# A change to a kernel

A Trainium2 kernel in raw Bass. Each change is traced through the code before it is run; then its result is given, and at the end why.

## The inputs

From the reference program:

~~~python
kernel_name = 'mk_rec_standalone_d1_rec_r8_0dc4d7'
~~~

The reference program's inputs, by name, type and shape:

~~~text
r_x_idx: int32 [2048, 26]
L0_rec_embed_table: float32 [26, 12500, 16]
L0_rec_w1_table: float32 [26, 12500]
L0_rec_w1_bias: float32 [1]
L0_rec_mlp_w1: float32 [416, 400]
L0_rec_mlp_b1: float32 [400]
L0_rec_mlp_w2: float32 [400, 400]
L0_rec_mlp_b2: float32 [400]
L0_rec_mlp_w3: float32 [400, 1]
L0_rec_mlp_b3: float32 [1]
L0_rec_cin_w0: float32 [128, 26, 26]
L0_rec_cin_w1: float32 [128, 128, 26]
L0_rec_cin_w2: float32 [128, 128, 26]
L0_rec_lin_w: float32 [384, 1]
L0_rec_lin_b: float32 [1]
~~~

## The kernel

This version passes the check below. Parts that the changes do not touch are left out, as marked.

~~~python
from contextlib import ExitStack
import numpy as np
import concourse.bass as bass
from concourse import mybir
F32 = mybir.dt.float32
F32R = mybir.dt.float32r
I32 = mybir.dt.int32
ALU = mybir.AluOpType
ACT = mybir.ActivationFunctionType
AX = mybir.AxisListType
P = 128
BANK = 512
QUAD = BANK // P
GROUPS = (9, 9, 8)
LOOKS = 2
LEAD = 2
COLS = 98
WIDE = 26
SHARES = 4
def look_tables():
    rows = np.arange(P)[:, None] + P * np.arange(SHARES)[None, :]
    return rows.astype(np.float32), np.broadcast_to(np.arange(WIDE, dtype=np.float32), (P, WIDE))
def pair_tables(f_all, one, low):
    first = [sum(GROUPS[:g]) for g in range(3)]
    within = [(first[g] + i, first[g] + j) for g in range(3) for i in range(GROUPS[g]) for j in range(i, GROUPS[g])]
    cross = [(first[g] + i, first[h] + j) for g, h in ((0, 1), (0, 2), (1, 2))
             for i in range(GROUPS[g]) for j in range(GROUPS[h])]
    nw = len(within)
    place = {p: n for n, p in enumerate(within)}
    columns = within + [None, ()] + cross
    pick = np.zeros((P, 2, len(columns)), np.float32)
    for e in range(2):
        for c, pair in enumerate(columns):
            if pair is None:
                pick[one, e, c] = 1.0
            else:
                for x in pair:
                    pick[f_all * e + x, e, c] = 1.0
                    pick[low + f_all * e + x, e, c] = 1.0
    to_sq = np.zeros((P, 3, nw), np.float32)
    for g in range(3):
        for i in range(GROUPS[g]):
            for j in range(GROUPS[g]):
                a, b = sorted((first[g] + i, first[g] + j))
                row = i * GROUPS[g] + j
                if a == b:
                    to_sq[row, g, place[a, a]] = 1.0
                else:
                    to_sq[row, g, place[a, b]] = 0.5
                    to_sq[row, g, place[a, a]] = -0.5
                    to_sq[row, g, place[b, b]] = -0.5
    cross_sq = np.zeros((P, 2, nw), np.float32)
    for n, (a, b) in enumerate(cross):
        for x in (a, b):
            cross_sq[n % P, n // P, place[x, x]] = -0.5
    put = np.zeros((P, 2, P), np.float32)
    for e in range(2):
        for x in range(f_all):
            put[x, e, f_all * e + x] = 1.0
            put[x, e, low + f_all * e + x] = 1.0
    fm = np.zeros((P, 5), np.float32)
    for g in range(3):
        n = GROUPS[g]
        fm[0:n * n, g] = 0.5 * (1.0 - np.eye(n)).reshape(-1)
    fm[:, 3] = 1.0
    fm[0:len(cross) - P, 4] = 1.0
    flat = [np.eye(P, dtype=np.float32), to_sq, cross_sq, put, fm, *look_tables()]
    return pick.reshape(P, -1), np.concatenate([x.reshape(P, -1) for x in flat], axis=1)
def deepfm_cin_kernel(nc, x_idx, rows, w1_bias, mlp_w1, mlp_b1, mlp_w2, mlp_b2, mlp_w3, mlp_b3,
                      cin_w0, cin_w1, cin_w2, lin_w, lin_b, out):
    N, F = x_idx.shape
    R = rows.shape[1]
    D = R - 1
    V = rows.shape[0] // F
    K = cin_w0.shape[0]
    H = mlp_w1.shape[1]
    T = N // P
    HALF = F // 2
    N1, N2, N3 = GROUPS
    F2, F3 = N1, N1 + N2
    NW = sum(n * (n + 1) // 2 for n in GROUPS)
    ROW1 = NW
    NROW = NW + 1
    ORD = [N1 * N1, N2 * N2, N3 * N3]
    X12, X13, X23 = N1 * N2, N1 * N3, N2 * N3
    NX_ = X12 + X13 + X23
    WO = [0, ORD[0], ORD[0] + ORD[1]]
    XO = sum(ORD)
    LINO = XO + NX_
    NCOL = LINO + F
    NC = 3
    CK = [NW, P, NX_ - P]
    PICKS = [P, P, NX_ - P]
    NQ = 4
    NU = NQ * NC
    NX = 2
    NPROD = NX + NU
    RING = 3
    C8 = D // 2
    XR = 2 * F
    ONE = XR
    LO = 64
    XK = LO + XR
    HC = H // 4
    LAST = V - COLS * (P - 1)
    YCOL = BANK - T
    assert COLS * P >= V > COLS * (P - 1) and WIDE * SHARES >= COLS and WIDE * R <= YCOL and K * F <= LOOKS * COLS * R
    assert K == P and XR < LO and NROW <= P and D == 16 and N % P == 0 and F == sum(GROUPS) and X12 <= P
    with ExitStack() as ctx:
        def sb(name, shape, dt=F32):
            return ctx.enter_context(nc.sbuf_tensor(name, shape, dt))
        def psum(name):
            return ctx.enter_context(nc.psum_tensor(name, [P, BANK], F32))
        def sem(name):
            return ctx.enter_context(nc.semaphore(name))
        pick_np, tables_np = pair_tables(F, ONE, LO)
        pick_dram = nc.inline_tensor(pick_np, name="pick_table").ap()
        tables_dram = nc.inline_tensor(tables_np, name="weight_tables").ap()
        idx_raw = sb("idx_raw", [P, T, F], I32)
# ... lines 120 to 123 left out
        EMB = 6
        emb = [sb(f"emb{t}", [P, F, R]) for t in range(EMB)]
        by_pos = sb("by_pos", [P, D, F])
        xt = [sb(f"xt{b}", [P, C8, P], F32R) for b in range(2)]
        x32 = [sb(f"x32_{b}", [XK, 4, P]) for b in range(2)]
        z_hi = sb("z_hi", [P, NC, BANK], F32R)
        z_lo = sb("z_lo", [P, NC, BANK], F32R)
        left = sb("left", [P, 2, BANK])
        acc = [sb(f"acc{q}", [P, BANK]) for q in range(2)]
        prod_sum = sb("prod_sum", [P, BANK])
        tri = sb("tri", [XK, BANK])
        pick = sb("pick", [P, 2, P + NX_], F32R)
        tables = sb("tables", [P, tables_np.shape[1]])
        o = P
        ident = tables[:, 0:P]
        to_sq = tables[:, o:o + 3 * NW].rearrange("p (g w) -> p g w", g=3)
        o += 3 * NW
        cross_sq = tables[:, o:o + 2 * NW].rearrange("p (c w) -> p c w", c=2)
        o += 2 * NW
        put = tables[:, o:o + 2 * P].rearrange("p (e r) -> p e r", e=2)
        o += 2 * P
        fm = tables[:, o:o + 5]
        o += 5
        share_row = tables[:, o:o + SHARES]
        o += SHARES
        place = tables[:, o:o + WIDE]
        w0 = sb("w0", [P, F, F])
        LW = COLS * R
# ... lines 152 to 174 left out
        yl = sb("yl", [F, 2 * NX_])
        t_moved = sb("t_moved", [X12, 2, N3])
        t_part = sb("t_part", [X12, N3])
        t_pad = sb("t_pad", [X12, F])
        w2_space = w2[:].rearrange("p k f -> p (k f)")
        moved = w2_space[:, 0:3 * NCOL].rearrange("p (g c) -> p g c", g=3)
        total = w2_space[:, 3 * NCOL:6 * NCOL].rearrange("p (g c) -> p g c", g=3)
        by_row = sb("by_row", [P, 6, P])
        zlin = sb("zlin", [F, P])
        zw_hi = sb("zw_hi", [P, NC, P], F32R)
        zw_lo = sb("zw_lo", [P, NC, P], F32R)
        zl_hi = sb("zl_hi", [P, 2, P], F32R)
        zl_lo = sb("zl_lo", [P, 2, P], F32R)
        zt_hi = sb("zt_hi", [P, 2, LO + XR + LO], F32R)
        zt_lo = sb("zt_lo", [P, 2, LO + XR + LO], F32R)
        m1_raw = sb("m1_raw", [P, C8, H])
# ... lines 191 to 208 left out
        y12_dram = nc.dram_tensor("y12_scratch", (X12, NX_), F32).ap()
        y13_dram = nc.dram_tensor("y13_scratch", (X13, X13 + X23), F32).ap()
        y23_dram = nc.dram_tensor("y23_scratch", (X23, X23), F32).ap()
        yl_dram = nc.dram_tensor("yl_scratch", (F, 2 * NX_), F32).ap()
        ps_s = [psum(f"ps_s{c}") for c in range(RING)]
        ps_t = psum("ps_t")
        ps_q = [psum("ps_q0"), psum("ps_q1")]
# ... lines 216 to 219 left out
        m1_zeroed, const_ready, moved_zeroed = sem("m1_zeroed"), sem("const_ready"), sem("moved_zeroed")
# ... lines 221 to 225 left out
        y_copied, y_stored, y_moved = sem("y_copied"), sem("y_stored"), sem("y_moved")
        t_step, total_ready = sem("t_step"), sem("total_ready")
        by_row_done, by_row_copied = sem("by_row_done"), sem("by_row_copied")
        za_done, zlin_done, zlin_copied, zl_done = sem("za_done"), sem("zlin_done"), sem("zlin_copied"), sem("zl_done")
        zw_hi_ready, zw_lo_ready = sem("zw_hi_ready"), sem("zw_lo_ready")
        zl_hi_ready, zl_lo_ready = sem("zl_hi_ready"), sem("zl_lo_ready")
        zt_hi_ready, zt_lo_ready = sem("zt_hi_ready"), sem("zt_lo_ready")
        m1_hi_ready, m2_hi_ready = sem("m1_hi_ready"), sem("m2_hi_ready")
        m1_lo_ready, m2_lo_ready, bias_ready = sem("m1_lo_ready"), sem("m2_lo_ready"), sem("bias_ready")
# ... lines 235 to 241 left out
        hi_ready = sem("hi_ready")
# ... lines 243 to 249 left out
        def x_no(t, h):
            return NPROD * t + h
        def s_no(t, u):
            return NPROD * t + NX + u
        def looks(t):
            return LOOKS if LEAD <= t < T else 0
        def look_no(t, i):
            return LOOKS * (t - LEAD) + i
        KEYS = {3: 0, 7: 1}
        ROWS = {5: 0, 9: 1}
        PICKED = {7: 0, 11: 1}
        def joined(t):
            return 0 < t < T - 1
        CONSTS = 17
        MOVES = N1 + N1 + N2 + N1 + N3 + N2 + 6 + 2
        block = ctx.enter_context(nc.Block())
        @block.sync
        def _(sp):
# ... lines 268 to 272 left out
            sp.dma_start(w0[:], cin_w0).then_inc(w0_in, 16)
            sp.dma_start(tables[:], tables_dram).then_inc(tables_in, 16)
            sp.dma_start(pick[:].rearrange("p e c -> p (e c)").bitcast(F32), pick_dram).then_inc(pick_in, 16)
            sp.wait_ge(m1_zeroed, 1)
            by_pair = mlp_w1.rearrange("(c k) h -> k c h", k=XR)
# ... lines 278 to 289 left out
            def move(g, col, n_b, n_d, n_c, src, offset, st_a, st_c, st_b):
                n_a = GROUPS[g]
                for a in range(n_a):
                    sp.dma_start(moved[a * n_c:(a + 1) * n_c, g, col:col + n_b * n_d].rearrange("c (b d) -> c b d", d=n_d),
                                 bass.AP(src.tensor, src.offset + offset + a * st_a, [[st_c, n_c], [st_b, n_b], [1, n_d]])
                                 ).then_inc(y_moved, 16)
            W = NX_
# ... lines 297 to 299 left out
            W = X13 + X23
            move(0, WO[2], N3, N3, N1, y13_dram, 0, N3 * W, N3, W)
            move(2, XO, N1, N2, N3, y13_dram, X13, W, N2, N3 * W)
            W = X23
            move(1, WO[2], N3, N3, N2, y23_dram, 0, N3 * W, N3, W)
            W, S = 2 * NX_, NX_
            def move_lin(g, col, n, row, offset, st_a):
                n_a = GROUPS[g]
                sp.dma_start(moved[0:n_a * n_a, g, LINO + col:LINO + col + n],
                             bass.AP(yl_dram.tensor, yl_dram.offset + row * W + offset,
                                     [[st_a, n_a], [W, n_a], [1, n]])).then_inc(y_moved, 16)
# ... lines 311 to 324 left out
        def _(pool):
            pool.iota(row_base[:], pattern=[[V, F]], base=0, channel_multiplier=0).then_inc(base_ready, 1)
            for t in range(T):
                if t < 2:
                    pool.wait_ge(ix_ready, t + 1)
                if t >= EMB:
                    pool.wait_ge(by_pos_ready, 2 * (t - EMB + 1))
                    pool.wait_ge(row_sums, t - EMB + 1)
                for f in range(F - looks(t)):
                    pool.indirect_dma_start(emb[t % EMB][:, f, :], None, rows,
                                            bass.IndirectOffsetOnAxis(row_ix[:, t, f:f + 1], 0)
                                            ).then_inc(gathered[t], 16)
        def within(mat, g, width):
            n, s = GROUPS[g], sum(GROUPS[:g])
            base = mat
            return bass.AP(base.tensor, base.offset + s * width + s, [list(base.ap)[0], [width, n], [1, n]])
        def across(mat, g, h, width, swapped=False):
            n, m = GROUPS[g], GROUPS[h]
            s, r = sum(GROUPS[:g]), sum(GROUPS[:h])
            off, st = (r * width + s, [[1, n], [width, m]]) if swapped else (s * width + r, [[width, n], [1, m]])
            return bass.AP(mat.tensor, mat.offset + off, [list(mat.ap)[0]] + st)
        ACROSS = ((0, 1, 0, X12), (0, 2, X12, X13), (1, 2, X12 + X13, X23))
        @block.scalar
        def _(act):
# ... lines 349 to 363 left out
            def copy_by_position(t):
                act.wait_ge(gathered[t], 16 * (F - looks(t)))
                if looks(t):
                    act.wait_ge(looked, look_no(t, LOOKS))
                for h in range(2):
                    act.activation(by_pos[:, 8 * h:8 * h + 8, :],
                                   emb[t % EMB][:, :, 8 * h:8 * h + 8].rearrange("p f d -> p d f"),
                                   ACT.Copy).then_inc(by_pos_ready, 1)
            def x_high(t, h):
                act.wait_ge(filled, x_no(t, h) + 1)
                ps = ps_s[x_no(t, h) % RING][0:XR, :].rearrange("p (c n) -> p c n", c=4)
                act.activation(x32[t % 2][LO * h:LO * h + XR], ps, ACT.Copy)
                act.activation(xt[t % 2][0:XR, 4 * h:4 * h + 4, :], ps, ACT.Copy).then_inc(hi_ready, 1)
            def square(t, u):
                q, c = divmod(u, NC)
                ps, k = ps_s[s_no(t, u) % RING], (NROW, CK[1], CK[2])[c]
                act.wait_ge(filled, s_no(t, u) + 1)
                act.activation(z_hi[0:k, c, :], ps[0:k, :], ACT.Square)
                if c == 0:
                    if NQ * t + q >= 2:
                        act.wait_ge(prod_ready, NQ * t + q - 1)
                    act.activation(left[0:k, q % 2, :], ps[0:k, :], ACT.Square)
                act.activation(ps[0:k, :], ps[0:k, :], ACT.Square).then_inc(hi_ready, 1)
            def hidden1(t):
                act.wait_ge(h1_done, t + 1)
                act.activation(h1[:], ps_mlp[:, 0:H], ACT.Relu).then_inc(h1_ready, 1)
            def hidden1_high(t):
                act.wait_ge(h1t_done, t + 1)
                act.activation(h1t_hi[0:HC], ps_mlp[0:HC, :].rearrange("p (c n) -> p c n", c=4),
                               ACT.Copy).then_inc(h1t_hi_ready, 1)
            def tile(t):
                for u in range(NC, NU):
                    if u == NU - 1 and joined(t + 1):
                        copy_by_position(t + 1)
                    square(t, u)
                    if u == 5:
                        hidden1(t)
                    if u == 7:
                        hidden1_high(t)
                    if u == 9:
                        act.activation(first_all[:], emb[t % EMB][:, :, D], ACT.Copy,
                                       accum_out=first[:, t:t + 1]).then_inc(row_sums, 1)
            def start_tile(t):
                if not joined(t):
                    copy_by_position(t)
                x_high(t, 0)
                x_high(t, 1)
                for u in range(NC):
                    square(t, u)
# ... lines 413 to 436 left out
            act.wait_ge(m1_in, 16 * 3)
            act.activation(m1_hi[0:XK], m1_raw[0:XK], ACT.Copy).then_inc(m1_hi_ready, 1)
            act.wait_ge(m2_in, 16 * 2)
            act.activation(m2_hi[0:HC, 0:3, :], m2_raw[0:HC, 0:3, :], ACT.Copy).then_inc(m2_hi_ready, 1)
            act.activation(m2_hi[0:HC + 1, 3, :], m2_raw[0:HC + 1, 3, :], ACT.Copy).then_inc(m2_hi_ready, 1)
            for i in range(LOOKS):
                act.wait_ge(look_in[i], 32)
                act.activation(look_hi[i][:], look_raw[i][:], ACT.Copy).then_inc(look_hi_ready, 1)
            act.wait_ge(by_row_done, 1)
            for n, k in enumerate(ORD + [F, P, NX_ - P]):
                w = NW if n == 3 else NROW
                act.activation(by_row[0:k, n, 0:w], ps_q[n // 4][0:k, n % 4 * P:n % 4 * P + w],
                               ACT.Copy).then_inc(by_row_copied, 1)
            for c in (1, 2):
                act.activation(zw_hi[0:CK[c], c, 0:NROW], ps_q[1][0:CK[c], (c - 1) * P:(c - 1) * P + NROW], ACT.Copy,
                               scale=0.5).then_inc(zw_hi_ready, 1)
            act.wait_ge(t_step, 2)
            act.wait_ge(const_ready, CONSTS)
            for e in range(2):
                c = LO + F * e + F3
                act.activation(zt_hi[0:X12, e, c:c + N3], t_pad[:, F3:F], ACT.Copy, scale=0.5).then_inc(zt_hi_ready, 1)
            act.wait_ge(zlin_done, 1)
            act.activation(zlin[:, 0:NW], ps_q[0][0:F, 0:NW], ACT.Copy).then_inc(zlin_copied, 1)
            act.wait_ge(za_done, 1)
            act.activation(zw_hi[0:NW, 0, 0:NROW], ps_t[0:NW, 0:NROW], ACT.Copy).then_inc(zw_hi_ready, 1)
            act.wait_ge(zl_done, 1)
            act.activation(zl_hi[:], ps_q[0][:, 2 * P:4 * P].rearrange("p (e l) -> p e l", e=2),
                           ACT.Copy).then_inc(zl_hi_ready, 1)
            for t in range(T):
                tile(t)
                if t + 1 < T:
                    start_tile(t + 1)
        @block.vector
        def _(dve):
            dve.wait_ge(base_ready, 1)
            for n, ts in enumerate((slice(0, 1), slice(1, T))):
                dve.wait_ge(idx_in if n else idx0_in, 16)
                dve.tensor_scalar(idx_wrap[:, ts], idx_raw[:, ts], 0.0, float(V), ALU.is_lt,
                                  ALU.mult).then_inc(ix_step, 1)
                dve.wait_ge(ix_step, 2 * n + 1)
                dve.scalar_tensor_tensor(idx_sum[:, ts], idx_raw[:, ts], float(V - 1), idx_wrap[:, ts], ALU.min,
                                         ALU.add).then_inc(ix_step, 1)
                dve.wait_ge(ix_step, 2 * n + 2)
                dve.scalar_tensor_tensor(row_ix[:, ts], idx_sum[:, ts], 0.0,
                                         row_base[:].unsqueeze(1).to_broadcast([P, ts.stop - ts.start, F]),
                                         ALU.max, ALU.add).then_inc(ix_ready, 1)
            dve.memset(m1_raw[32:LO], 0.0).then_inc(m1_zeroed, 1)
            dve.memset(ones[:], 1.0).then_inc(const_ready, 1)
            for b in range(2):
                dve.memset(xt[b][32:LO].bitcast(F32), 1.0).then_inc(const_ready, 1)
                dve.memset(xt[b][96:P].bitcast(F32), 0.0).then_inc(const_ready, 1)
                dve.memset(x32[b][32:LO], 0.0).then_inc(const_ready, 1)
            dve.memset(h1t_hi[96:HC + 1, 3, :].bitcast(F32), 1.0).then_inc(const_ready, 1)
            dve.memset(zl_lo[LO:P].bitcast(F32), 0.0).then_inc(const_ready, 1)
            for r in (32, LO):
                dve.memset(m1_lo[r:r + 32].bitcast(F32), 0.0).then_inc(const_ready, 1)
            dve.memset(t_pad[:], 0.0).then_inc(const_ready, 1)
            dve.memset(zlin[:], 0.0).then_inc(const_ready, 1)
            dve.memset(zw_hi[:].bitcast(F32), 0.0).then_inc(const_ready, 1)
            dve.memset(zw_lo[:].bitcast(F32), 0.0).then_inc(const_ready, 1)
            dve.memset(zt_hi[:].bitcast(F32), 0.0).then_inc(const_ready, 1)
            dve.memset(zt_lo[:].bitcast(F32), 0.0).then_inc(const_ready, 1)
            MAGIC = 12582912.0
            look_base = row_base[:, F - LOOKS:F].unsqueeze(1).to_broadcast([P, T, LOOKS])
            dve.wait_ge(ix_ready, 2)
            dve.tensor_tensor(look_v[:], row_ix[:, :, F - LOOKS:F], look_base, ALU.subtract).then_inc(look_step, 1)
            dve.wait_ge(look_step, 1)
            dve.tensor_scalar(look_step1[:], look_v[:], 1.0 / COLS, (0.5 - COLS / 2) / COLS, ALU.mult,
                              ALU.add).then_inc(look_step, 1)
            dve.wait_ge(look_step, 2)
            dve.tensor_scalar(look_step2[:], look_step1[:], MAGIC, None, ALU.add).then_inc(look_step, 1)
            dve.wait_ge(look_step, 3)
            dve.tensor_scalar(look_row[:], look_step2[:], -MAGIC, None, ALU.add).then_inc(look_step, 1)
# ... lines 510 to 532 left out
            def x_low(t, h):
                dve.wait_ge(hi_ready, x_no(t, h) + 1)
                dve.tensor_tensor(xt[t % 2][LO:XK, 4 * h:4 * h + 4, :],
                                  ps_s[x_no(t, h) % RING][0:XR, :].rearrange("p (c n) -> p c n", c=4),
                                  xt[t % 2][0:XR, 4 * h:4 * h + 4, :].bitcast(F32),
                                  ALU.subtract).then_inc(lo_ready, 1)
            def z_low(t, u):
                k = CK[u % NC]
                dve.wait_ge(hi_ready, s_no(t, u) + 1)
                dve.tensor_tensor(z_lo[0:k, u % NC, :], ps_s[s_no(t, u) % RING][0:k, :],
                                  z_hi[0:k, u % NC, :].bitcast(F32), ALU.subtract).then_inc(lo_ready, 1)
            def times_left(t, q):
                dve.wait_ge(quad_done, NQ * t + q + 1)
                ps = ps_q[q % 2][0:NROW, :]
                dve.tensor_tensor(ps if q else acc[0][0:NROW, :], ps, left[0:NROW, q % 2, :],
                                  ALU.mult).then_inc(prod_ready, 1)
                if q == 0:
                    dve.nop().then_inc(q_bank_free, 1)
            def sum_of(q):
                return acc[q % 2] if q < NQ - 1 else prod_sum
            def add_product(t, q):
                dve.wait_ge(prod_ready, NQ * t + q + 1)
                if q == 3:
                    dve.wait_ge(q_bank_free, NQ * t + q)
                    if t:
                        dve.wait_ge(y_done, t)
                dve.tensor_tensor(sum_of(q)[0:NROW, :], ps_q[q % 2][0:NROW, :], acc[(q - 1) % 2][0:NROW, :],
                                  ALU.add).then_inc(q_bank_free, 1)
            def times_third(t):
                dve.wait_ge(third_done, t + 1)
                if t:
                    dve.wait_ge(y_done, t)
                dve.tensor_tensor(tri[:], ps_t[0:XK, :], x32[t % 2][:].rearrange("p c n -> p (c n)"),
                                  ALU.mult).then_inc(tri_prod, 1)
            def hidden1_low(t):
                dve.wait_ge(h1t_hi_ready, t + 1)
                dve.tensor_tensor(h1t_lo[0:HC], ps_mlp[0:HC, :].rearrange("p (c n) -> p c n", c=4),
                                  h1t_hi[0:HC].bitcast(F32), ALU.subtract).then_inc(h1t_lo_ready, 1)
            def hidden2(t):
                dve.wait_ge(h2_done, t + 1)
                dve.scalar_tensor_tensor(h2w3[:], ps_mlp[:, 0:H], 0.0, w3_all[:], ALU.max, ALU.mult,
                                         accum_out=mlp_out[:, t:t + 1]).then_inc(mlp_done, 1)
            def tile(t):
                for u in range(NC, NU):
                    q = u // NC - 1
                    if u % NC == 2:
                        times_left(t, q)
                    z_low(t, u)
                    if u % NC == 2 and q:
                        add_product(t, q)
                    if u == 7:
                        hidden1_low(t)
                    if looks(t + LEAD):
                        if u in PICKED:
                            pick_row(t + LEAD, PICKED[u])
                        if u - 2 in KEYS:
                            keys_to_one_hot(t + LEAD, KEYS[u - 2])
# ... lines 590 to 607 left out
            def keys_to_one_hot(t, i):
                dve.wait_ge(keys_out, look_no(t, i) + 1)
                dve.tensor_tensor(one_hot[:], ps_y[:, 0:P].unsqueeze(1).to_broadcast([P, SHARES, P]),
                                  share_row.unsqueeze(2).to_broadcast([P, SHARES, P]),
                                  ALU.is_equal).then_inc(one_hot_ready, 1)
# ... lines 613 to 637 left out
            for part2, cs in ((slice(0, HC), slice(0, 3)), (slice(0, HC + 1), slice(3, 4))):
                dve.tensor_tensor(m2_lo[part2, cs, :], m2_raw[part2, cs, :], m2_hi[part2, cs, :].bitcast(F32),
                                  ALU.subtract).then_inc(m2_lo_ready, 1)
            for i in range(LOOKS):
                dve.wait_ge(look_hi_ready, i + 1)
                dve.tensor_tensor(look_lo[i][:], look_raw[i][:], look_hi[i][:].bitcast(F32),
                                  ALU.subtract).then_inc(look_lo_ready, 1)
            dve.wait_ge(s_blocks, 1)
            dve.wait_ge(y_moved, 16 * MOVES)
            for g, ps in enumerate((ps_q[0], ps_q[1], ps_t)):
                dve.tensor_tensor(total[0:ORD[g], g, :], ps[0:ORD[g], 0:NCOL], moved[0:ORD[g], g, :],
                                  ALU.add).then_inc(total_ready, 1)
            dve.tensor_tensor(t_part[:], ps_y[0:X12, BANK - N3:BANK], t_moved[:, 0, :], ALU.add).then_inc(t_step, 1)
            dve.wait_ge(t_step, 1)
            dve.wait_ge(const_ready, CONSTS)
            dve.tensor_tensor(t_pad[:, F3:F], t_part[:], t_moved[:, 1, :], ALU.add).then_inc(t_step, 1)
            dve.wait_ge(zw_hi_ready, 2)
            for c in (1, 2):
                dve.scalar_tensor_tensor(zw_lo[0:CK[c], c, 0:NROW], ps_q[1][0:CK[c], (c - 1) * P:(c - 1) * P + NROW], 0.5,
                                         zw_hi[0:CK[c], c, 0:NROW].bitcast(F32), ALU.mult,
                                         ALU.subtract).then_inc(zw_lo_ready, 1)
            for e in range(2):
                c = LO + F * e + F3
                dve.wait_ge(zt_hi_ready, e + 1)
                dve.scalar_tensor_tensor(zt_lo[0:X12, e, c:c + N3], t_pad[:, F3:F], 0.5,
                                         zt_hi[0:X12, e, c:c + N3].bitcast(F32), ALU.mult,
                                         ALU.subtract).then_inc(zt_lo_ready, 1)
            dve.wait_ge(zw_hi_ready, 3)
            dve.tensor_tensor(zw_lo[0:NW, 0, 0:NROW], ps_t[0:NW, 0:NROW], zw_hi[0:NW, 0, 0:NROW].bitcast(F32),
                              ALU.subtract).then_inc(zw_lo_ready, 1)
            dve.wait_ge(zl_hi_ready, 1)
            dve.tensor_tensor(zl_lo[0:LO], ps_q[0][0:LO, 2 * P:4 * P].rearrange("p (e l) -> p e l", e=2),
                              zl_hi[0:LO].bitcast(F32), ALU.subtract).then_inc(zl_lo_ready, 1)
            for t in range(T):
                tile(t)
                if t + 1 < T:
# ... lines 674 to 678 left out
            dve.scalar_tensor_tensor(partial[:], mlp_out[:], bias[:, 0:1], first[:], ALU.add,
                                     ALU.add).then_inc(partial_ready, 1)
            times_third(T - 1)
            times_left(T - 1, NQ - 1)
# ... lines 683 to 687 left out
        def _(pe):
# ... lines 689 to 702 left out
            def swapped(mat, c, n, m):
                return mat[:, c:c + n * m].rearrange("p (a b) -> p b a", b=m)
# ... lines 705 to 726 left out
            def ring_bank(k):
                if k >= RING:
                    pe.wait_ge(lo_ready, k - RING + 1)
                return ps_s[k % RING]
            def x_half(t, h):
                ps = ring_bank(x_no(t, h))
                pe.wait_ge(by_pos_ready, 2 * t + h + 1)
                for c in range(4):
                    d = 2 * (4 * h + c)
                    mm = pe.transpose(ps[0:XR, c * P:(c + 1) * P],
                                      by_pos[:, d:d + 2, :].rearrange("p d f -> p (d f)"), ident)
                mm.then_inc(filled, 1)
            def picked(t, u):
                q, c = divmod(u, NC)
                h, e = divmod(q, 2)
                ps = ring_bank(s_no(t, u))
                if c == 0:
                    pe.wait_ge(lo_ready, x_no(t, h) + 1)
                pe.matmul(ps[0:PICKS[c], :], pick[:, e, c * P:c * P + PICKS[c]], xt[t % 2][:, 4 * h:4 * h + 4, :],
                          start=True, stop=True).then_inc(filled, 1)
            def main(t, u):
                q, c = divmod(u, NC)
                h, e = divmod(q, 2)
                g, k = NQ * t + q, CK[c]
                ps = ps_q[q % 2][0:NROW, :]
                if c == 0:
                    if g >= 2:
                        pe.wait_ge(q_bank_free, g - 1)
                    x = xt[t % 2]
                    pe.matmul(ps, zl_hi[:, e, 0:NROW], x[:, 4 * h:4 * h + 4, :], start=True, stop=False)
                    pe.matmul(ps, zl_lo[:, e, 0:NROW], x[:, 4 * h:4 * h + 4, :], start=False, stop=False)
                pe.wait_ge(lo_ready, s_no(t, u) + 1)
                hi_x, lo_x = z_hi[0:k, c, :], z_lo[0:k, c, :]
                hi_w, lo_w = zw_hi[0:k, c, 0:NROW], zw_lo[0:k, c, 0:NROW]
                pe.matmul(ps, hi_w, lo_x, start=False, stop=False)
                pe.matmul(ps, lo_w, hi_x, start=False, stop=False)
                mm = pe.matmul(ps, hi_w, hi_x, start=False, stop=(c == NC - 1))
                if c == 1:
                    if q == 0 and t:
                        pe.wait_ge(tri_prod, t)
                    w = slice(LO * (1 - h), LO * (1 - h) + XK)
                    pe.matmul(ps_t[0:XK, :], zt_hi[:, e, w], lo_x, start=(q == 0), stop=False)
                    pe.matmul(ps_t[0:XK, :], zt_lo[:, e, w], hi_x, start=False, stop=False)
                    mt = pe.matmul(ps_t[0:XK, :], zt_hi[:, e, w], hi_x, start=False, stop=(q == NQ - 1))
                    if q == NQ - 1:
                        mt.then_inc(third_done, 1)
                if c == NC - 1:
                    mm.then_inc(quad_done, 1)
            def sum_products(t):
                pe.wait_ge(tri_prod, t + 1)
                if looks(LEAD + min(t, T - 1 - LEAD)):
                    pe.wait_ge(looked, look_no(LEAD + min(t, T - 1 - LEAD), LOOKS))
                for j in range(QUAD):
                    pe.matmul(ps_y[:, YCOL + t:YCOL + t + 1], tri[:, j * P:(j + 1) * P], ones[0:XK, :],
                              start=(j == 0), stop=False)
                pe.wait_ge(q_bank_free, NQ * (t + 1))
                for j in range(QUAD):
                    mm = pe.matmul(ps_y[:, YCOL + t:YCOL + t + 1], prod_sum[0:NROW, j * P:(j + 1) * P], ones[0:NROW, :],
                                   start=False, stop=(j == QUAD - 1))
                mm.then_inc(y_done, 1)
            def hidden1(t):
                if t == 0:
                    pe.wait_ge(m1_hi_ready, 1)
                    pe.wait_ge(m1_lo_ready, 1)
                if t:
                    pe.wait_ge(mlp_done, t)
                x = xt[t % 2]
                pe.wait_ge(lo_ready, x_no(t, 1) + 1)
                for c in range(C8):
                    pe.matmul(ps_mlp[:, 0:H], x[0:XK, c, :], m1_hi[0:XK, c, :], start=(c == 0), stop=False)
                for c in range(C8):
                    mm = pe.matmul(ps_mlp[:, 0:H], x[0:96, c, :], m1_lo[0:96, c, :], start=False, stop=(c == C8 - 1))
                mm.then_inc(h1_done, 1)
            def hidden1_transposed(t):
                pe.wait_ge(h1_ready, t + 1)
                for c in range(4):
                    mm = pe.transpose(ps_mlp[0:HC, c * P:(c + 1) * P], h1[:, c * HC:(c + 1) * HC], ident)
                mm.then_inc(h1t_done, 1)
            def hidden2(t):
                if t == 0:
                    pe.wait_ge(m2_hi_ready, 2)
                    pe.wait_ge(m2_lo_ready, 2)
                pe.wait_ge(h1t_lo_ready, t + 1)
                for c in range(4):
                    kb = HC + (c == 3)
                    pe.matmul(ps_mlp[:, 0:H], h1t_lo[0:HC, c, :], m2_hi[0:HC, c, :], start=(c == 0), stop=False)
                    pe.matmul(ps_mlp[:, 0:H], h1t_hi[0:kb, c, :], m2_lo[0:kb, c, :], start=False, stop=False)
                    mm = pe.matmul(ps_mlp[:, 0:H], h1t_hi[0:kb, c, :], m2_hi[0:kb, c, :], start=False, stop=(c == 3))
                mm.then_inc(h2_done, 1)
            def keys(t, i):
                n = look_no(t, i)
                if n == 0:
                    pe.wait_ge(look_step, 10)
                if n:
                    pe.wait_ge(looked, n)
                pe.matmul(ps_y[:, 0:P], look_key[:, t, i:i + 1].to_broadcast([P, P]), ident,
                          start=True, stop=True).then_inc(keys_out, 1)
            def look_rows(t, i):
                n = look_no(t, i)
                if n < LOOKS:
                    pe.wait_ge(look_lo_ready, i + 1)
                pe.wait_ge(one_hot_ready, n + 1)
                for j in range(SHARES):
                    ws = slice(j * WIDE * R, min((j + 1) * WIDE, COLS) * R)
                    o = ps_y[:, 0:ws.stop - ws.start]
                    pe.matmul(o, one_hot[:, j, :], look_hi[i][:, ws], start=(j == 0), stop=False)
                    mm = pe.matmul(o, one_hot[:, j, :], look_lo[i][:, ws], start=False, stop=(j == SHARES - 1))
                mm.then_inc(rows_out, 1)
# ... lines 835 to 843 left out
            for n, col, k in blocks:
                o = ps_q[n // 4][0:k, n % 4 * P:(n % 4 + 1) * P]
                for g in range(3):
                    mm = pe.matmul(o[:, 0:NW], total[0:ORD[g], g, col:col + k], to_sq[0:ORD[g], g, :],
                                   start=(g == 0), stop=(g == 2))
                if n != 3:
                    j = n if n < 3 else n - 1
                    pe.matmul(o[:, ROW1:NROW], ap_[:, col:col + k], lin[:, 0:1], start=True, stop=False)
                    mm = pe.matmul(o[:, ROW1:NROW], ident[0:k, 0:k], fm[0:k, j:j + 1], start=False, stop=True)
            mm.then_inc(by_row_done, 1)
            pe.wait_ge(by_row_copied, 6)
            pe.wait_ge(t_step, 2)
            pe.matmul(ps_q[0][0:F, 0:NW], ident[0:F, 0:F], by_row[0:F, 3, 0:NW], start=True, stop=False)
            pe.matmul(ps_q[0][0:F, 0:NW], t_pad[:], cross_sq[0:X12, 0, :], start=False, stop=True).then_inc(zlin_done, 1)
            za = ps_t[0:NW, 0:NROW]
            for g in range(3):
                pe.matmul(za, to_sq[0:ORD[g], g, :], by_row[0:ORD[g], g, 0:NROW], start=(g == 0), stop=False)
            pe.matmul(za, cross_sq[:, 0, :], by_row[:, 4, 0:NROW], start=False, stop=False)
            pe.matmul(za, cross_sq[0:NX_ - P, 1, :], by_row[0:NX_ - P, 5, 0:NROW], start=False,
                      stop=True).then_inc(za_done, 1)
            pe.wait_ge(zlin_copied, 1)
            for e in range(2):
                mm = pe.matmul(ps_q[0][:, (2 + e) * P:(3 + e) * P], put[0:F, e, :], zlin[:], start=True, stop=True)
            mm.then_inc(zl_done, 1)
            pe.wait_ge(zw_lo_ready, 3)
            pe.wait_ge(zl_lo_ready, 1)
            pe.wait_ge(zt_lo_ready, 2)
            for t in range(T):
                after = t + 1 if t + 1 < T else None
# ... lines 873 to 908 left out
def kernel(**inputs):
# ... lines 910 to 923 left out
    args = [nc.dram_tensor(k, a.shape, mybir.dt.from_np(a.dtype), kind="ExternalInput").ap() for k, a in arrays.items()]
    out = nc.dram_tensor("out", (arrays["x_idx"].shape[0], 1), F32, kind="ExternalOutput").ap()
# ... lines 926 to 928 left out
~~~

## The check

Each version is built for the chip and then run in the instruction-level simulator with its race detector on. The run must end, and the outputs must be finite and agree with the reference within bounds. A version can fail by a data race, a semaphore race, a deadlock, NaN or inf, wrong values, a read of memory that it has not written, or a refusal by the build. The simulator fills memory that was never written with NaN and refuses most reads of bytes that still belong to an earlier tile.

## Change 1, to the kernel above

~~~diff
--- before.py
+++ after.py
@@ -20,14 +20,14 @@
 def look_tables():
     rows = np.arange(P)[:, None] + P * np.arange(SHARES)[None, :]
     return rows.astype(np.float32), np.broadcast_to(np.arange(WIDE, dtype=np.float32), (P, WIDE))
-def pair_tables(f_all, one, low):
+def pair_tables(f_all, one, low, lin_row):
     first = [sum(GROUPS[:g]) for g in range(3)]
     within = [(first[g] + i, first[g] + j) for g in range(3) for i in range(GROUPS[g]) for j in range(i, GROUPS[g])]
     cross = [(first[g] + i, first[h] + j) for g, h in ((0, 1), (0, 2), (1, 2))
              for i in range(GROUPS[g]) for j in range(GROUPS[h])]
     nw = len(within)
     place = {p: n for n, p in enumerate(within)}
-    columns = within + [None, ()] + cross
+    columns = within + [None, cross[-1]] + cross[:-1] + [(x,) for x in range(f_all)]
     pick = np.zeros((P, 2, len(columns)), np.float32)
     for e in range(2):
         for c, pair in enumerate(columns):
@@ -37,7 +37,7 @@
                 for x in pair:
                     pick[f_all * e + x, e, c] = 1.0
                     pick[low + f_all * e + x, e, c] = 1.0
-    to_sq = np.zeros((P, 3, nw), np.float32)
+    to_sq = np.zeros((P, 3, P), np.float32)
     for g in range(3):
         for i in range(GROUPS[g]):
             for j in range(GROUPS[g]):
@@ -49,15 +49,14 @@
                     to_sq[row, g, place[a, b]] = 0.5
                     to_sq[row, g, place[a, a]] = -0.5
                     to_sq[row, g, place[b, b]] = -0.5
-    cross_sq = np.zeros((P, 2, nw), np.float32)
+    cross_sq = np.zeros((P, 2, P), np.float32)
     for n, (a, b) in enumerate(cross):
         for x in (a, b):
             cross_sq[n % P, n // P, place[x, x]] = -0.5
-    put = np.zeros((P, 2, P), np.float32)
-    for e in range(2):
-        for x in range(f_all):
-            put[x, e, f_all * e + x] = 1.0
-            put[x, e, low + f_all * e + x] = 1.0
+    cross_sq[(len(cross) - 1) % P, 1, P - 1] = 0.5
+    put = np.zeros((P, lin_row + f_all), np.float32)
+    for x in range(f_all):
+        put[x, lin_row + x] = 1.0
     fm = np.zeros((P, 5), np.float32)
     for g in range(3):
         n = GROUPS[g]
@@ -89,8 +88,8 @@
     LINO = XO + NX_
     NCOL = LINO + F
     NC = 3
-    CK = [NW, P, NX_ - P]
-    PICKS = [P, P, NX_ - P]
+    LIN = 96
+    CK = [P, P, LIN + F]
     NQ = 4
     NU = NQ * NC
     NX = 2
@@ -105,7 +104,7 @@
     LAST = V - COLS * (P - 1)
     YCOL = BANK - T
     assert COLS * P >= V > COLS * (P - 1) and WIDE * SHARES >= COLS and WIDE * R <= YCOL and K * F <= LOOKS * COLS * R
-    assert K == P and XR < LO and NROW <= P and D == 16 and N % P == 0 and F == sum(GROUPS) and X12 <= P
+    assert K == P and XR < LO and NROW < P and NX_ - P - 1 == LIN and D == 16 and N % P == 0 and F == sum(GROUPS) and X12 <= P
     with ExitStack() as ctx:
         def sb(name, shape, dt=F32):
             return ctx.enter_context(nc.sbuf_tensor(name, shape, dt))
@@ -113,7 +112,7 @@
             return ctx.enter_context(nc.psum_tensor(name, [P, BANK], F32))
         def sem(name):
             return ctx.enter_context(nc.semaphore(name))
-        pick_np, tables_np = pair_tables(F, ONE, LO)
+        pick_np, tables_np = pair_tables(F, ONE, LO, LIN)
         pick_dram = nc.inline_tensor(pick_np, name="pick_table").ap()
         tables_dram = nc.inline_tensor(tables_np, name="weight_tables").ap()
         idx_raw = sb("idx_raw", [P, T, F], I32)
@@ -132,16 +131,16 @@
         acc = [sb(f"acc{q}", [P, BANK]) for q in range(2)]
         prod_sum = sb("prod_sum", [P, BANK])
         tri = sb("tri", [XK, BANK])
-        pick = sb("pick", [P, 2, P + NX_], F32R)
+        pick = sb("pick", [P, 2, sum(CK)], F32R)
         tables = sb("tables", [P, tables_np.shape[1]])
         o = P
         ident = tables[:, 0:P]
-        to_sq = tables[:, o:o + 3 * NW].rearrange("p (g w) -> p g w", g=3)
-        o += 3 * NW
-        cross_sq = tables[:, o:o + 2 * NW].rearrange("p (c w) -> p c w", c=2)
-        o += 2 * NW
-        put = tables[:, o:o + 2 * P].rearrange("p (e r) -> p e r", e=2)
+        to_sq = tables[:, o:o + 3 * P].rearrange("p (g w) -> p g w", g=3)
+        o += 3 * P
+        cross_sq = tables[:, o:o + 2 * P].rearrange("p (c w) -> p c w", c=2)
         o += 2 * P
+        put = tables[:, o:o + LIN + F]
+        o += LIN + F
         fm = tables[:, o:o + 5]
         o += 5
         share_row = tables[:, o:o + SHARES]
@@ -175,16 +174,13 @@
         yl = sb("yl", [F, 2 * NX_])
         t_moved = sb("t_moved", [X12, 2, N3])
         t_part = sb("t_part", [X12, N3])
-        t_pad = sb("t_pad", [X12, F])
+        t_pad = sb("t_pad", [X12, LIN + F])
         w2_space = w2[:].rearrange("p k f -> p (k f)")
         moved = w2_space[:, 0:3 * NCOL].rearrange("p (g c) -> p g c", g=3)
         total = w2_space[:, 3 * NCOL:6 * NCOL].rearrange("p (g c) -> p g c", g=3)
         by_row = sb("by_row", [P, 6, P])
-        zlin = sb("zlin", [F, P])
         zw_hi = sb("zw_hi", [P, NC, P], F32R)
         zw_lo = sb("zw_lo", [P, NC, P], F32R)
-        zl_hi = sb("zl_hi", [P, 2, P], F32R)
-        zl_lo = sb("zl_lo", [P, 2, P], F32R)
         zt_hi = sb("zt_hi", [P, 2, LO + XR + LO], F32R)
         zt_lo = sb("zt_lo", [P, 2, LO + XR + LO], F32R)
         m1_raw = sb("m1_raw", [P, C8, H])
@@ -226,9 +222,8 @@
         y_copied, y_stored, y_moved = sem("y_copied"), sem("y_stored"), sem("y_moved")
         t_step, total_ready = sem("t_step"), sem("total_ready")
         by_row_done, by_row_copied = sem("by_row_done"), sem("by_row_copied")
-        za_done, zlin_done, zlin_copied, zl_done = sem("za_done"), sem("zlin_done"), sem("zlin_copied"), sem("zl_done")
+        za_done, zlin_done = sem("za_done"), sem("zlin_done")
         zw_hi_ready, zw_lo_ready = sem("zw_hi_ready"), sem("zw_lo_ready")
-        zl_hi_ready, zl_lo_ready = sem("zl_hi_ready"), sem("zl_lo_ready")
         zt_hi_ready, zt_lo_ready = sem("zt_hi_ready"), sem("zt_lo_ready")
         m1_hi_ready, m2_hi_ready = sem("m1_hi_ready"), sem("m2_hi_ready")
         m1_lo_ready, m2_lo_ready, bias_ready = sem("m1_lo_ready"), sem("m2_lo_ready"), sem("bias_ready")
@@ -260,7 +255,7 @@
         PICKED = {7: 0, 11: 1}
         def joined(t):
             return 0 < t < T - 1
-        CONSTS = 17
+        CONSTS = 15
         MOVES = N1 + N1 + N2 + N1 + N3 + N2 + 6 + 2
         block = ctx.enter_context(nc.Block())
         @block.sync
@@ -376,9 +371,11 @@
                 act.activation(xt[t % 2][0:XR, 4 * h:4 * h + 4, :], ps, ACT.Copy).then_inc(hi_ready, 1)
             def square(t, u):
                 q, c = divmod(u, NC)
-                ps, k = ps_s[s_no(t, u) % RING], (NROW, CK[1], CK[2])[c]
+                ps, k = ps_s[s_no(t, u) % RING], (P, P, LIN)[c]
                 act.wait_ge(filled, s_no(t, u) + 1)
                 act.activation(z_hi[0:k, c, :], ps[0:k, :], ACT.Square)
+                if c == 2:
+                    act.activation(z_hi[LIN:LIN + F, c, :], ps[LIN:LIN + F, :], ACT.Copy)
                 if c == 0:
                     if NQ * t + q >= 2:
                         act.wait_ge(prod_ready, NQ * t + q - 1)
@@ -447,21 +444,18 @@
                 w = NW if n == 3 else NROW
                 act.activation(by_row[0:k, n, 0:w], ps_q[n // 4][0:k, n % 4 * P:n % 4 * P + w],
                                ACT.Copy).then_inc(by_row_copied, 1)
-            for c in (1, 2):
-                act.activation(zw_hi[0:CK[c], c, 0:NROW], ps_q[1][0:CK[c], (c - 1) * P:(c - 1) * P + NROW], ACT.Copy,
+            for c, k in ((1, P), (2, LIN)):
+                act.activation(zw_hi[0:k, c, 0:NROW], ps_q[1][0:k, (c - 1) * P:(c - 1) * P + NROW], ACT.Copy,
                                scale=0.5).then_inc(zw_hi_ready, 1)
             act.wait_ge(t_step, 2)
             act.wait_ge(const_ready, CONSTS)
             for e in range(2):
                 c = LO + F * e + F3
-                act.activation(zt_hi[0:X12, e, c:c + N3], t_pad[:, F3:F], ACT.Copy, scale=0.5).then_inc(zt_hi_ready, 1)
+                act.activation(zt_hi[0:X12, e, c:c + N3], t_pad[:, LIN + F3:LIN + F], ACT.Copy, scale=0.5).then_inc(zt_hi_ready, 1)
             act.wait_ge(zlin_done, 1)
-            act.activation(zlin[:, 0:NW], ps_q[0][0:F, 0:NW], ACT.Copy).then_inc(zlin_copied, 1)
+            act.activation(zw_hi[LIN:LIN + F, 2, 0:NW], ps_q[0][LIN:LIN + F, 0:NW], ACT.Copy).then_inc(zw_hi_ready, 1)
             act.wait_ge(za_done, 1)
-            act.activation(zw_hi[0:NW, 0, 0:NROW], ps_t[0:NW, 0:NROW], ACT.Copy).then_inc(zw_hi_ready, 1)
-            act.wait_ge(zl_done, 1)
-            act.activation(zl_hi[:], ps_q[0][:, 2 * P:4 * P].rearrange("p (e l) -> p e l", e=2),
-                           ACT.Copy).then_inc(zl_hi_ready, 1)
+            act.activation(zw_hi[:, 0, 0:NROW], ps_t[:, 0:NROW], ACT.Copy).then_inc(zw_hi_ready, 1)
             for t in range(T):
                 tile(t)
                 if t + 1 < T:
@@ -487,11 +481,9 @@
                 dve.memset(xt[b][96:P].bitcast(F32), 0.0).then_inc(const_ready, 1)
                 dve.memset(x32[b][32:LO], 0.0).then_inc(const_ready, 1)
             dve.memset(h1t_hi[96:HC + 1, 3, :].bitcast(F32), 1.0).then_inc(const_ready, 1)
-            dve.memset(zl_lo[LO:P].bitcast(F32), 0.0).then_inc(const_ready, 1)
             for r in (32, LO):
                 dve.memset(m1_lo[r:r + 32].bitcast(F32), 0.0).then_inc(const_ready, 1)
             dve.memset(t_pad[:], 0.0).then_inc(const_ready, 1)
-            dve.memset(zlin[:], 0.0).then_inc(const_ready, 1)
             dve.memset(zw_hi[:].bitcast(F32), 0.0).then_inc(const_ready, 1)
             dve.memset(zw_lo[:].bitcast(F32), 0.0).then_inc(const_ready, 1)
             dve.memset(zt_hi[:].bitcast(F32), 0.0).then_inc(const_ready, 1)
@@ -650,24 +642,24 @@
             dve.tensor_tensor(t_part[:], ps_y[0:X12, BANK - N3:BANK], t_moved[:, 0, :], ALU.add).then_inc(t_step, 1)
             dve.wait_ge(t_step, 1)
             dve.wait_ge(const_ready, CONSTS)
-            dve.tensor_tensor(t_pad[:, F3:F], t_part[:], t_moved[:, 1, :], ALU.add).then_inc(t_step, 1)
+            dve.tensor_tensor(t_pad[:, LIN + F3:LIN + F], t_part[:], t_moved[:, 1, :], ALU.add).then_inc(t_step, 1)
             dve.wait_ge(zw_hi_ready, 2)
-            for c in (1, 2):
-                dve.scalar_tensor_tensor(zw_lo[0:CK[c], c, 0:NROW], ps_q[1][0:CK[c], (c - 1) * P:(c - 1) * P + NROW], 0.5,
-                                         zw_hi[0:CK[c], c, 0:NROW].bitcast(F32), ALU.mult,
+            for c, k in ((1, P), (2, LIN)):
+                dve.scalar_tensor_tensor(zw_lo[0:k, c, 0:NROW], ps_q[1][0:k, (c - 1) * P:(c - 1) * P + NROW], 0.5,
+                                         zw_hi[0:k, c, 0:NROW].bitcast(F32), ALU.mult,
                                          ALU.subtract).then_inc(zw_lo_ready, 1)
             for e in range(2):
                 c = LO + F * e + F3
                 dve.wait_ge(zt_hi_ready, e + 1)
-                dve.scalar_tensor_tensor(zt_lo[0:X12, e, c:c + N3], t_pad[:, F3:F], 0.5,
+                dve.scalar_tensor_tensor(zt_lo[0:X12, e, c:c + N3], t_pad[:, LIN + F3:LIN + F], 0.5,
                                          zt_hi[0:X12, e, c:c + N3].bitcast(F32), ALU.mult,
                                          ALU.subtract).then_inc(zt_lo_ready, 1)
             dve.wait_ge(zw_hi_ready, 3)
-            dve.tensor_tensor(zw_lo[0:NW, 0, 0:NROW], ps_t[0:NW, 0:NROW], zw_hi[0:NW, 0, 0:NROW].bitcast(F32),
+            dve.tensor_tensor(zw_lo[LIN:LIN + F, 2, 0:NW], ps_q[0][LIN:LIN + F, 0:NW],
+                              zw_hi[LIN:LIN + F, 2, 0:NW].bitcast(F32), ALU.subtract).then_inc(zw_lo_ready, 1)
+            dve.wait_ge(zw_hi_ready, 4)
+            dve.tensor_tensor(zw_lo[:, 0, 0:NROW], ps_t[:, 0:NROW], zw_hi[:, 0, 0:NROW].bitcast(F32),
                               ALU.subtract).then_inc(zw_lo_ready, 1)
-            dve.wait_ge(zl_hi_ready, 1)
-            dve.tensor_tensor(zl_lo[0:LO], ps_q[0][0:LO, 2 * P:4 * P].rearrange("p (e l) -> p e l", e=2),
-                              zl_hi[0:LO].bitcast(F32), ALU.subtract).then_inc(zl_lo_ready, 1)
             for t in range(T):
                 tile(t)
                 if t + 1 < T:
@@ -742,7 +734,7 @@
                 ps = ring_bank(s_no(t, u))
                 if c == 0:
                     pe.wait_ge(lo_ready, x_no(t, h) + 1)
-                pe.matmul(ps[0:PICKS[c], :], pick[:, e, c * P:c * P + PICKS[c]], xt[t % 2][:, 4 * h:4 * h + 4, :],
+                pe.matmul(ps[0:CK[c], :], pick[:, e, c * P:c * P + CK[c]], xt[t % 2][:, 4 * h:4 * h + 4, :],
                           start=True, stop=True).then_inc(filled, 1)
             def main(t, u):
                 q, c = divmod(u, NC)
@@ -752,13 +744,10 @@
                 if c == 0:
                     if g >= 2:
                         pe.wait_ge(q_bank_free, g - 1)
-                    x = xt[t % 2]
-                    pe.matmul(ps, zl_hi[:, e, 0:NROW], x[:, 4 * h:4 * h + 4, :], start=True, stop=False)
-                    pe.matmul(ps, zl_lo[:, e, 0:NROW], x[:, 4 * h:4 * h + 4, :], start=False, stop=False)
                 pe.wait_ge(lo_ready, s_no(t, u) + 1)
                 hi_x, lo_x = z_hi[0:k, c, :], z_lo[0:k, c, :]
                 hi_w, lo_w = zw_hi[0:k, c, 0:NROW], zw_lo[0:k, c, 0:NROW]
-                pe.matmul(ps, hi_w, lo_x, start=False, stop=False)
+                pe.matmul(ps, hi_w, lo_x, start=(c == 0), stop=False)
                 pe.matmul(ps, lo_w, hi_x, start=False, stop=False)
                 mm = pe.matmul(ps, hi_w, hi_x, start=False, stop=(c == NC - 1))
                 if c == 1:
@@ -844,7 +833,7 @@
             for n, col, k in blocks:
                 o = ps_q[n // 4][0:k, n % 4 * P:(n % 4 + 1) * P]
                 for g in range(3):
-                    mm = pe.matmul(o[:, 0:NW], total[0:ORD[g], g, col:col + k], to_sq[0:ORD[g], g, :],
+                    mm = pe.matmul(o[:, 0:NW], total[0:ORD[g], g, col:col + k], to_sq[0:ORD[g], g, 0:NW],
                                    start=(g == 0), stop=(g == 2))
                 if n != 3:
                     j = n if n < 3 else n - 1
@@ -853,20 +842,16 @@
             mm.then_inc(by_row_done, 1)
             pe.wait_ge(by_row_copied, 6)
             pe.wait_ge(t_step, 2)
-            pe.matmul(ps_q[0][0:F, 0:NW], ident[0:F, 0:F], by_row[0:F, 3, 0:NW], start=True, stop=False)
-            pe.matmul(ps_q[0][0:F, 0:NW], t_pad[:], cross_sq[0:X12, 0, :], start=False, stop=True).then_inc(zlin_done, 1)
-            za = ps_t[0:NW, 0:NROW]
+            zlin = ps_q[0][0:LIN + F, 0:NW]
+            pe.matmul(zlin, put[0:F, :], by_row[0:F, 3, 0:NW], start=True, stop=False)
+            pe.matmul(zlin, t_pad[:], cross_sq[0:X12, 0, 0:NW], start=False, stop=True).then_inc(zlin_done, 1)
+            za = ps_t[:, 0:NROW]
             for g in range(3):
                 pe.matmul(za, to_sq[0:ORD[g], g, :], by_row[0:ORD[g], g, 0:NROW], start=(g == 0), stop=False)
             pe.matmul(za, cross_sq[:, 0, :], by_row[:, 4, 0:NROW], start=False, stop=False)
             pe.matmul(za, cross_sq[0:NX_ - P, 1, :], by_row[0:NX_ - P, 5, 0:NROW], start=False,
                       stop=True).then_inc(za_done, 1)
-            pe.wait_ge(zlin_copied, 1)
-            for e in range(2):
-                mm = pe.matmul(ps_q[0][:, (2 + e) * P:(3 + e) * P], put[0:F, e, :], zlin[:], start=True, stop=True)
-            mm.then_inc(zl_done, 1)
-            pe.wait_ge(zw_lo_ready, 3)
-            pe.wait_ge(zl_lo_ready, 1)
+            pe.wait_ge(zw_lo_ready, 4)
             pe.wait_ge(zt_lo_ready, 2)
             for t in range(T):
                 after = t + 1 if t + 1 < T else None
~~~

### Trace

1. Hunks in order.
 - `pair_tables`: new argument; `columns` reordered and extended; `to_sq` and `cross_sq` P wide; `cross_sq[(len(cross) - 1) % P, 1, P - 1] = 0.5`; `put` becomes `(P, lin_row + f_all)`.
 - Constants: `LIN = 96`, `CK = [P, P, LIN + F]`, `PICKS` removed, assert changed.
 - Buffers: `pick` is `sum(CK)` wide, table views re-cut, `t_pad` widened; `zlin`, `zl_hi`, `zl_lo` removed.
 - Semaphores: `zlin_copied`, `zl_done`, `zl_hi_ready`, `zl_lo_ready` removed; `CONSTS` 17 to 15.
 - Scalar: `square` row counts, a Copy for rows 96 up, a new `zw_hi` write from `ps_q[0]`.
 - Vector: two memsets gone, `t_pad` columns shifted, a new `zw_lo` write, new wait values.
 - Tensor: `picked` sizes, `main` loses the zl matmuls, setup of `zlin` and `za` changed, final wait is `zw_lo_ready` 4.

2. Sizes. GROUPS (9, 9, 8) give F=26, NW=45+45+36=126, NROW=127, NX_=81+72+72=225. The assert needs 127<128 and 225-128-1=96=LIN: both hold. `columns` has 126+2+224+26=378 entries, and `sum(CK)`=128+128+122=378, so the pick DMA shapes agree.

3. Does each chunk pick what its weights expect? Columns 0..125 are within pairs, 126 is None, 127 is cross[224]. Columns 128..255 are cross[0..127]. Columns 256..351 are cross[128..223], and 352..377 are the 26 single features, which land at chunk 2 rows 96..121. Chunk 1 keeps its rows, so `zt_hi[0:X12, ...]` still meets pairs 0..80.

4. Table offsets. Flattened widths after the identity are 384, 256, 122, 5, then the look tables. The views advance by `3 * P`, `2 * P`, `LIN + F`, 5, SHARES, so every view lands on its array. Space: `pick` grows 200 bytes, `t_pad` 384 and tables shrink by 124 columns; `zlin`, `zl_hi`, `zl_lo` free 2560. Usage falls.

5. Weight of the moved pair. The old row 96 of chunk 2 had 0.5 times `by_row[96, 5, :]`. Now `za` contracts `cross_sq[0:NX_ - P, 1, :]` with `by_row[0:97, 5, 0:NROW]`; 224 % 128 = 96, so column 127 gives `za` row 127 = 0.5 * by_row[96, 5, :]. The -0.5 diagonal entries for that pair stay. Row 126 gets only zero columns, so the constant 1 of z row 126 is weighted by 0 although K rose from 126 to 128. Values agree.

6. Linear weights. `pe.matmul(zlin, put[0:F, :], by_row[0:F, 3, 0:NW]...)` has K=26, M=122, N=126; `put[x, 96 + x] = 1` sends row x to row 96+x. The second matmul adds `t_pad` [81, 122] against `cross_sq[0:X12, 0, 0:NW]`, with t in columns 96+18=114..121, the rest zeroed by `dve.memset(t_pad[:], 0.0)`. Old rows 18..25 become 114..121: the same result shifted by 96. Column 126 of `zw_hi[96:122, 2]` is not written here; who fills it? `dve.memset(zw_hi[:].bitcast(F32), 0.0)` does, and the old `zlin` was zero there as well.

7. `square` at c=2. The matmul fills `ps[0:122, :]`. The Square writes `z_hi[0:96, 2]`, the Copy writes `z_hi[96:122, 2]`, then Square in place on `ps[0:96]` increments `hi_ready`. Rows 96..121 of `ps` therefore stay as x, and `z_low` with k=122 makes x minus its high part. Does the increment cover the Copy? The Trainium skill's PSUM page calls the ScalarE queue strict FIFO, and the Copy precedes the incrementing instruction. Start partition 96 with 26 rows ends at 122, inside the last quadrant, on both operands.

8. c=0: k=128, so `z_hi` and `left` rows 0..127 are written, and `z_low` covers 128. `main` reads 128 rows, all of them written. `times_left` reads only `left[0:NROW]`. Row 127 of `ps` is real data now.

9. `main` accumulation. `start=(c == 0)` is on the first matmul into `ps_q[q % 2]` after the waits; the others have start=False. Each quad has nine matmuls, the last at c=2 with the increment of `quad_done`. The wait `q_bank_free` still precedes the start: for g=0 none, g=2 waits 1, the last g = 4T-1 waits 4T-2. The first start clears bits over the quadrants of rows 0..126, the range all nine write. The linear term x times weight now comes through chunk 2 as hi·lo, lo·hi and hi·hi, with hi and lo of x summed by `pick` at rows 26e+x and 64+26e+x.

10. Semaphore counts. `const_ready`: ones 1, the b loop 6, `h1t_hi` 1, `m1_lo` 2, `t_pad` 1, zw 2, zt 2: 15 = CONSTS. `zw_hi_ready`: c=1 gives 1, c=2 gives 2, linear 3, c=0 gives 4, all on the scalar engine. Vector waits 2, 3 and 4 ahead of the matching subtractions. `zw_lo_ready` goes 1, 2, 3, 4, and the tensor engine waits 4. All increments of each come from one engine, so a value has one meaning.

11. Could the setup waits form a cycle? Vector writes `t_pad` (t_step 2) before waiting `zw_hi_ready` 2. Scalar gets `by_row_done`, copies six, gives `zw_hi_ready` 2, then waits t_step 2. Tensor waits `by_row_copied` 6 and t_step 2, then gives `zlin_done` and `za_done` without a further wait. Scalar then reaches 3 and 4, vector reaches `zw_lo_ready` 4. No wait points backwards.

12. PSUM during setup. `zlin` now covers rows 0..121 of `ps_q[0]`, columns 0..125, over the row blocks there. Those are read by the scalar copies counted in `by_row_copied` 6, awaited first. Next, the scalar reads `ps_q[0]` after `zlin_done` while tensor writes `ps_t`: different banks. The vector reads `ps_q[0]` only after `zw_hi_ready` 3, by when the scalar's read is over; the scalar may then be on `ps_t`. With the old `zlin_copied` wait gone, can the first `main` overwrite `ps_q[0]` early? `pe.wait_ge(zw_lo_ready, 4)` comes before the tile loop, and vector's read of `ps_q[0]` is increment 3. The same wait closes `ps_t`, whose last reader is increment 4.

13. Write order on `zw_hi`. The scalar writes c=1 and c=2 before `act.wait_ge(const_ready, CONSTS)`. The vector engine issues the memsets ahead of its `total_ready` increments; the tensor wait for those is in the part left out. The later linear and c=0 writes follow the explicit `const_ready` wait, so the new accesses do not rest on that part. `zw_lo` memset and writes share the vector queue, and its strict order covers the overlap.

14. `xt` loses the zl readers in `main`; on the tensor engine `picked` and `hidden1` remain. Removing a reader loosens the reuse, and the removed matmuls carried no wait of their own. `z_hi[:, 2]` has the added Copy behind the same `filled` wait as the Square, so its overwrite is ordered like that of the neighbouring rows.

15. Operands. `zw_lo[96:122, 2, 0:126]` takes one PSUM input and one SBUF input, all starting at 96. `hi_w` is [122, 127] against [122, 512]. `za` is 128 by 127 fp32, inside a bank. The new writes to the F32R operands `z_hi`, `zw_hi` and `zw_lo` are made as F32R by scalar or vector. `start_tile` on vector and lines 835 to 843 are left out; nothing printed suggests a removed name there.

16. Weighing: no fault found. The riskiest new access is vector's read of `ps_q[0][96:122]` before the bank's reuse by tile 0, closed by `pe.wait_ge(zw_lo_ready, 4)`; next is the moved pair's weight, closed by the 0.5 entry at column 127. The forecast is that the version passes, with residual risk in the lines left out.

Verdict before the run: it passes the check (chance of passing: 90 in 100).

### Result

The version passed the check. It also gave the right result on a Trainium2 chip.

## Why change 1 passed

A near version failed with a data race:

~~~text
RaceCondition: Single-core race (core 0)
WRITE(ps_s2) without proper synchronization with prior op READ(ps_s2) which is Activation instruction #35, but this WRITE is only synchronized with Activation instructions through #31.
Prior Instruction I-1374 : ACT Activation out=[dt.float32@left_set:[[1024, 127], [1, 512]]] in=[dt.float32@ps_s2_set:[[512, 127], [1, 512]], 0, 1, 0] func=ActivationFunctionType.Square 
Current Instruction I-1375 : ACT Activation out=[dt.float32@ps_s2_set:[[512, 128], [1, 512]]] in=[dt.float32@ps_s2_set:[[512, 128], [1, 512]], 0, 1, 0] func=ActivationFunctionType.Square  update:S[hi_ready]++1
~~~

From that version to this one:

~~~diff
--- before.py
+++ after.py
@@ -380,5 +380,5 @@
                     if NQ * t + q >= 2:
                         act.wait_ge(prod_ready, NQ * t + q - 1)
-                    act.activation(left[0:NROW, q % 2, :], ps[0:NROW, :], ACT.Square)
+                    act.activation(left[0:k, q % 2, :], ps[0:k, :], ACT.Square)
                 act.activation(ps[0:k, :], ps[0:k, :], ACT.Square).then_inc(hi_ready, 1)
             def hidden1(t):
@@ -442,5 +442,5 @@
             act.wait_ge(by_row_done, 1)
             for n, k in enumerate(ORD + [F, P, NX_ - P]):
-                w = NROW
+                w = NW if n == 3 else NROW
                 act.activation(by_row[0:k, n, 0:w], ps_q[n // 4][0:k, n % 4 * P:n % 4 * P + w],
                                ACT.Copy).then_inc(by_row_copied, 1)
~~~

The place most easily broken is `square` at c=0. Its row count rises from `NROW` (127) to 128, and the in-place `act.activation(ps[0:k, :], ps[0:k, :], ACT.Square)` follows a read of the same bank into `left`. Here that read is `left[0:k, q % 2, :], ps[0:k, :]`, so it covers exactly the rows later overwritten.

The near version kept `NROW` in the `left` line. Its other difference, `w = NROW` for block 3 of `by_row`, reads `ps_q[0]` and not `ps_s2`, so it is not the reported pair. Its message names the pair: I-1374 reads `[512, 127]` of ps_s2, and I-1375 reads and writes `[512, 128]`. No semaphore lies between them.

The deciding rule comes from the message together with the pass: the checker rejects this unsynchronised ScalarE read followed by an in-place write when the row extents overlap but differ, and accepts it when they match. How the checker reaches that decision is not printed. The Trainium skill's PSUM page calls the ScalarE queue strict FIFO. It does not say that this settles an overwrite of bytes an earlier instruction read, so the message is stricter than that wording.

At c=2 the Copy reads `ps[LIN:LIN + F, :]`, disjoint from the write to rows 0..95, and the Square there reads exactly those rows. The weights hold too: row 127 takes 0.5 through `cross_sq`, and row 126 has weight zero.

The trace in hindsight. The forecast was right. No step's conclusion is false, but step 13 gives a weak reason: it rests the `zw_lo` overlap on the vector queue's strict order, and the near version's message shows, on the scalar engine, that the checker does not always accept queue order alone. The printed `dve.wait_ge(const_ready, CONSTS)` before those writes is enough to order them after the memset. The value side was decided by steps 3, 5 and 6 and the reuse side by step 12; the numbers of steps 2 and 10 recount correctly (378 columns, 15 constants, four `zw_lo_ready` increments).

Step 8 noted that rows 0..127 of `left` are written, but did not set the extent of that read against the in-place write after it, the pair on which the near version failed. Step 16 named a different access as riskiest.

Step 7 leaned on strict FIFO for completion. Steps 13 and 15 left parts to lines left out, and step 14 closed the reuse of `z_hi` without the tensor loop, whose body is left out. The pass and the correct chip result settle these doubts for this version.

To carry over. When a row count shared by an in-place PSUM write changes, compare the row extent of each unsynchronised earlier read of that bank on the same engine with the write: equal or disjoint extents passed here, while 127 against 128 was reported as a race.
